# Reordering of the tensor engine's final step, and earlier splitting of the top-layer weights on the scalar and vector engines

A Trainium2 kernel in raw Bass, reviewed for correctness before it was run.

## The reference

~~~python
import numpy as np
import jax
import jax.numpy as jnp
def _softmax(x, axis=-1):
    return jax.nn.softmax(x, axis=axis)
def _gelu(x):
    return jax.nn.gelu(x, approximate=True)
def _silu(x):
    return jax.nn.silu(x)
def _sigmoid(x):
    return jax.nn.sigmoid(x)
def _layernorm(x, axis=-1, eps=1e-05):
    m = jnp.mean(x, axis=axis, keepdims=True)
    v = jnp.var(x, axis=axis, keepdims=True)
    return (x - m) / jnp.sqrt(v + eps)
def _scatter_add(tgt, idx, src, axis=0):
    return tgt.at[idx].add(src)
def _segment_sum(src, seg, n):
    return jax.ops.segment_sum(src, seg, n)
kernel_name = 'mk_dlrm_tower_d1_rec_r8_49f18b'
def setup_inputs(seed: int=0):
    np.random.seed(seed)
    _w = jnp.asarray
    def _rec_inputs():
        import jax
        import jax.numpy as jnp
        _tk = jax.random.key(seed)
        ids = jnp.stack([jax.random.randint(jax.random.fold_in(_tk, 200 + f), (2048,), 0, v, jnp.int32) for f, v in enumerate([125000, 12500, 1250, 1250, 1250, 1000, 1000, 12500, 12500, 1250, 12500, 1250, 1000, 12500, 1000, 12500, 12500, 1250, 12500, 1250, 1000, 1000, 1250, 1000, 1250, 1250])], axis=1)
        tbl_0 = 0.05 * jax.random.normal(jax.random.fold_in(_tk, 500 + 0), (125000, 128), jnp.float32)
        tbl_1 = 0.05 * jax.random.normal(jax.random.fold_in(_tk, 500 + 1), (12500, 128), jnp.float32)
        tbl_2 = 0.05 * jax.random.normal(jax.random.fold_in(_tk, 500 + 2), (1250, 128), jnp.float32)
        tbl_3 = 0.05 * jax.random.normal(jax.random.fold_in(_tk, 500 + 3), (1250, 128), jnp.float32)
        tbl_4 = 0.05 * jax.random.normal(jax.random.fold_in(_tk, 500 + 4), (1250, 128), jnp.float32)
        tbl_5 = 0.05 * jax.random.normal(jax.random.fold_in(_tk, 500 + 5), (1000, 128), jnp.float32)
        tbl_6 = 0.05 * jax.random.normal(jax.random.fold_in(_tk, 500 + 6), (1000, 128), jnp.float32)
        tbl_7 = 0.05 * jax.random.normal(jax.random.fold_in(_tk, 500 + 7), (12500, 128), jnp.float32)
        tbl_8 = 0.05 * jax.random.normal(jax.random.fold_in(_tk, 500 + 8), (12500, 128), jnp.float32)
        tbl_9 = 0.05 * jax.random.normal(jax.random.fold_in(_tk, 500 + 9), (1250, 128), jnp.float32)
        tbl_10 = 0.05 * jax.random.normal(jax.random.fold_in(_tk, 500 + 10), (12500, 128), jnp.float32)
        tbl_11 = 0.05 * jax.random.normal(jax.random.fold_in(_tk, 500 + 11), (1250, 128), jnp.float32)
        tbl_12 = 0.05 * jax.random.normal(jax.random.fold_in(_tk, 500 + 12), (1000, 128), jnp.float32)
        tbl_13 = 0.05 * jax.random.normal(jax.random.fold_in(_tk, 500 + 13), (12500, 128), jnp.float32)
        tbl_14 = 0.05 * jax.random.normal(jax.random.fold_in(_tk, 500 + 14), (1000, 128), jnp.float32)
        tbl_15 = 0.05 * jax.random.normal(jax.random.fold_in(_tk, 500 + 15), (12500, 128), jnp.float32)
        tbl_16 = 0.05 * jax.random.normal(jax.random.fold_in(_tk, 500 + 16), (12500, 128), jnp.float32)
        tbl_17 = 0.05 * jax.random.normal(jax.random.fold_in(_tk, 500 + 17), (1250, 128), jnp.float32)
        tbl_18 = 0.05 * jax.random.normal(jax.random.fold_in(_tk, 500 + 18), (12500, 128), jnp.float32)
        tbl_19 = 0.05 * jax.random.normal(jax.random.fold_in(_tk, 500 + 19), (1250, 128), jnp.float32)
        tbl_20 = 0.05 * jax.random.normal(jax.random.fold_in(_tk, 500 + 20), (1000, 128), jnp.float32)
        tbl_21 = 0.05 * jax.random.normal(jax.random.fold_in(_tk, 500 + 21), (1000, 128), jnp.float32)
        tbl_22 = 0.05 * jax.random.normal(jax.random.fold_in(_tk, 500 + 22), (1250, 128), jnp.float32)
        tbl_23 = 0.05 * jax.random.normal(jax.random.fold_in(_tk, 500 + 23), (1000, 128), jnp.float32)
        tbl_24 = 0.05 * jax.random.normal(jax.random.fold_in(_tk, 500 + 24), (1250, 128), jnp.float32)
        tbl_25 = 0.05 * jax.random.normal(jax.random.fold_in(_tk, 500 + 25), (1250, 128), jnp.float32)
        _rk = jax.random.fold_in(_tk, 7)
        r_dense_features = -0.000520686 + 1.00062 * jax.random.normal(jax.random.fold_in(_rk, 101), (2048, 128), jnp.float32)
        W_top1 = 0.0405887 * jax.random.normal(jax.random.fold_in(_tk, 801), (607, 512), jnp.float32)
        W_top2 = 0.0441942 * jax.random.normal(jax.random.fold_in(_tk, 802), (512, 256), jnp.float32)
        W_top3 = 0.0625 * jax.random.normal(jax.random.fold_in(_tk, 803), (256, 1), jnp.float32)
        b_top1 = jnp.zeros((512,), jnp.float32)
        b_top2 = jnp.zeros((256,), jnp.float32)
        return (r_dense_features, ids, tbl_0, tbl_1, tbl_2, tbl_3, tbl_4, tbl_5, tbl_6, tbl_7, tbl_8, tbl_9, tbl_10, tbl_11, tbl_12, tbl_13, tbl_14, tbl_15, tbl_16, tbl_17, tbl_18, tbl_19, tbl_20, tbl_21, tbl_22, tbl_23, tbl_24, tbl_25, W_top1, b_top1, W_top2, b_top2, W_top3)
    r_dense_features, ids, tbl_0, tbl_1, tbl_2, tbl_3, tbl_4, tbl_5, tbl_6, tbl_7, tbl_8, tbl_9, tbl_10, tbl_11, tbl_12, tbl_13, tbl_14, tbl_15, tbl_16, tbl_17, tbl_18, tbl_19, tbl_20, tbl_21, tbl_22, tbl_23, tbl_24, tbl_25, W_top1, b_top1, W_top2, b_top2, W_top3 = _rec_inputs()
    def _L0_rec_setup():
        import jax, jax.numpy as jnp
        import numpy as np
        F = 26
        N = F + 1
        _TRIU_I, _TRIU_J = np.triu_indices(N, k=1)
        key = jax.random.key(seed)
        k1, k2 = jax.random.split(key)
        B, D = (2048, 128)
        dense_features = jax.random.normal(k1, (B, D), dtype=jnp.float32)
        sparse_features = jax.random.normal(k2, (B, F, D), dtype=jnp.float32)
        return {'dense_features': dense_features, 'sparse_features': sparse_features}
    _L0_rec_all = _L0_rec_setup()
    _L0_rec_in = {k: v for k, v in _L0_rec_all.items() if k in ()}
    del _L0_rec_all
    return {'r_dense_features': r_dense_features, 'ids': ids, 'tbl_0': tbl_0, 'tbl_1': tbl_1, 'tbl_2': tbl_2, 'tbl_3': tbl_3, 'tbl_4': tbl_4, 'tbl_5': tbl_5, 'tbl_6': tbl_6, 'tbl_7': tbl_7, 'tbl_8': tbl_8, 'tbl_9': tbl_9, 'tbl_10': tbl_10, 'tbl_11': tbl_11, 'tbl_12': tbl_12, 'tbl_13': tbl_13, 'tbl_14': tbl_14, 'tbl_15': tbl_15, 'tbl_16': tbl_16, 'tbl_17': tbl_17, 'tbl_18': tbl_18, 'tbl_19': tbl_19, 'tbl_20': tbl_20, 'tbl_21': tbl_21, 'tbl_22': tbl_22, 'tbl_23': tbl_23, 'tbl_24': tbl_24, 'tbl_25': tbl_25, 'W_top1': W_top1, 'b_top1': b_top1, 'W_top2': W_top2, 'b_top2': b_top2, 'W_top3': W_top3}
def reference(r_dense_features, ids, tbl_0, tbl_1, tbl_2, tbl_3, tbl_4, tbl_5, tbl_6, tbl_7, tbl_8, tbl_9, tbl_10, tbl_11, tbl_12, tbl_13, tbl_14, tbl_15, tbl_16, tbl_17, tbl_18, tbl_19, tbl_20, tbl_21, tbl_22, tbl_23, tbl_24, tbl_25, W_top1, b_top1, W_top2, b_top2, W_top3):
    import jax
    import jax.numpy as jnp
    def _L0_rec_ref(dense_features, sparse_features):
        import jax, jax.numpy as jnp
        import numpy as np
        F = 26
        N = F + 1
        _TRIU_I, _TRIU_J = np.triu_indices(N, k=1)
        combined = jnp.concatenate([dense_features[:, None, :], sparse_features], axis=1)
        interactions = jnp.einsum('bnd,bmd->bnm', combined, combined)
        interactions_flat = interactions[:, _TRIU_I, _TRIU_J]
        return jnp.concatenate([dense_features, interactions_flat], axis=1)
    e = jnp.stack([tbl_0[ids[:, 0]], tbl_1[ids[:, 1]], tbl_2[ids[:, 2]], tbl_3[ids[:, 3]], tbl_4[ids[:, 4]], tbl_5[ids[:, 5]], tbl_6[ids[:, 6]], tbl_7[ids[:, 7]], tbl_8[ids[:, 8]], tbl_9[ids[:, 9]], tbl_10[ids[:, 10]], tbl_11[ids[:, 11]], tbl_12[ids[:, 12]], tbl_13[ids[:, 13]], tbl_14[ids[:, 14]], tbl_15[ids[:, 15]], tbl_16[ids[:, 16]], tbl_17[ids[:, 17]], tbl_18[ids[:, 18]], tbl_19[ids[:, 19]], tbl_20[ids[:, 20]], tbl_21[ids[:, 21]], tbl_22[ids[:, 22]], tbl_23[ids[:, 23]], tbl_24[ids[:, 24]], tbl_25[ids[:, 25]]], axis=1)
    z = _L0_rec_ref(r_dense_features, e)
    z = z.reshape(z.shape[0], -1)
    h = jnp.concatenate([z, r_dense_features], axis=1)
    h = jnp.maximum(h @ W_top1 + b_top1, 0.0)
    h = jnp.maximum(h @ W_top2 + b_top2, 0.0)
    y = h @ W_top3
    return y
_drawn_inputs = setup_inputs
def setup_inputs(seed=0):
    import zlib
    import numpy as np
    out = dict(_drawn_inputs(seed))
    spreads = {'b_top1': (0.0, 0.1), 'b_top2': (0.0, 0.1)}
    factors = {}
    for name, (base, spread) in spreads.items():
        noise = np.random.default_rng([zlib.crc32(name.encode()), seed]).standard_normal(out[name].shape)
        drawn = base * np.exp(spread * noise) if base else spread * noise
        out[name] = jnp.asarray(drawn.astype(out[name].dtype))
    for name, factor in factors.items():
        out[name] = (out[name] * factor).astype(out[name].dtype)
    return out
~~~

## The kernel before

This version passed the check below.

~~~python
import concourse.bass as bass
from concourse import mybir
from contextlib import ExitStack
P = 128
def rectangles(n):
    room = -(-n * (n - 1) // 2 // P) * P
    for rows in range(n, 0, -1):
        found, j1, at = [], n, 0
        while j1 > 1:
            for r in range(min(rows, j1 - 1), 0, -1):
                rest = (j1 - r) * (j1 - r - 1) // 2
                left, step = j1 - r - 1, max(r - 1, 1)
                least = (left // step) * step * (step - 1) // 2
                if at + r * (j1 - 1) + rest + least <= room:
                    break
            found.append((j1 - r, j1, at))
            at += r * (j1 - 1)
            j1 -= r
        if at <= room:
            return found, room
    raise ValueError(n)
def chunk_rows(n_rows):
    return max(r for r in range(1, P + 1) if n_rows % r == 0)
def dlrm_tower(nc, cold_ids, hot_ids, dense, cold, hot, w_dense, w_pairs, b1, w2, b2, w3, out):
    fp32, fp32r, int32 = mybir.dt.float32, mybir.dt.float32r, mybir.dt.int32
    ACT, ALU = mybir.ActivationFunctionType, mybir.AluOpType
    B, D = dense.shape
    HOT = len(hot)
    N = 1 + len(cold) + HOT
    NC = 1 + len(cold)
    H1, H2 = w2.shape[1] * P, w2.shape[2]
    M1, M2 = H1 // P, H2 // P
    TILES = B // P
    SIDES = 2
    STEPS = TILES // SIDES
    SB = SIDES * P
    RECTANGLES, PLACES = rectangles(N)
    C = PLACES // P
    Q = 4
    GROUPS = [range(q, min(q + Q, NC)) for q in range(0, NC, Q)]
    S = 32
    R = chunk_rows(hot[0].shape[0])
    CH = [t.shape[0] // R for t in hot]
    assert all(t.shape[0] % R == 0 for t in hot)
    AHEAD = 2
    OH = 3
    PER_VISIT = 512 // SB
    OH_CHUNKS = [max(CH[o::OH]) for o in range(OH)]
    LOTS = [range(h, min(h + PER_VISIT, HOT)) for h in range(0, HOT, PER_VISIT)]
    NT = 3
    VISITS = [("T", side, q) for side in range(SIDES) for q in range(len(GROUPS))] \
        + [("hot", 0, m) for m in range(len(LOTS))]
    BANK = [n % NT for n in range(SIDES * len(GROUPS))] \
        + [NT - 1 if m == len(LOTS) - 1 else m % 2 for m in range(len(LOTS))]
    per_step = [BANK.count(k) for k in range(NT)]
    before_loop = [BANK[-len(LOTS):].count(k) for k in range(NT)]
    def visit(i, what, side, q):
        n = VISITS.index((what, side, q))
        k = BANK[n]
        return k, i * per_step[k] + (before_loop[k] + BANK[:n].count(k))
    def filled(i, side, q):
        n = VISITS.index(("T", side, q))
        k = BANK[n]
        return k, i * BANK[:SIDES * len(GROUPS)].count(k) + BANK[:n + 1].count(k)
    def on_scalar(q):
        return q % 2 == 0
    ctx = ExitStack()
    with ctx:
        def sb(name, shape, dt=fp32):
            return ctx.enter_context(nc.sbuf_tensor(name, shape, dt))
        def pb(name):
            return ctx.enter_context(nc.psum_tensor(name, [P, 512], fp32))
        def sem(name):
            return ctx.enter_context(nc.semaphore(name))
        idx = [sb(f"idx{s}", [P, NC - 1], int32) for s in range(SIDES)]
        rows = [sb(f"rows{s}", [P, NC, D]) for s in range(SIDES)]
        featT = [sb(f"featT{s}", [P, P * N + S]) for s in range(SIDES)]
        square_whole = sb("square", [P, S * S])
        square = square_whole[:, 0:(N - 1) * S].rearrange("p (j i) -> p j i", i=S)
        pairs = sb("pairs", [P, PLACES])
        pairsT = [sb(f"pairsT_{x}", [P, C, SB], fp32r) for x in ("high", "low")]
        denseT = [sb(f"denseT_{x}", [P, SB], fp32r) for x in ("high", "low")]
        hid1_whole = sb("hid1_whole", [P, M1, SB])
        hid1 = [sb(f"hid1_{x}", [P, M1, SB], fp32r) for x in ("high", "low")]
        hid2 = sb("hid2", [P, M2, SB])
        ident = sb("ident", [P, P])
        row_no_int = sb("row_no_int", [P, max(CH)], int32)
        row_no = sb("row_no", [P, max(CH)])
        ids_wide = sb("ids_wide", [P, HOT, SB], int32)
        onehot = [sb(f"onehot{o}", [P, OH_CHUNKS[o], SB], fp32r) for o in range(OH)]
        table = [[sb(f"table{h}_{x}", [P, CH[h], D], fp32r) for x in ("high", "low")] for h in range(HOT)]
        wd = [sb(f"wd_{x}", [P, H1], fp32r) for x in ("high", "low")]
        wp = [sb(f"wp_{x}", [P, C, H1], fp32r) for x in ("high", "low")]
        w2s = [sb(f"w2_{x}", [P, M1, H2], fp32r) for x in ("high", "low")]
        w3s = sb("w3s", [P, M2])
        b1s = sb("b1s", [P, M1])
        b2s = sb("b2s", [P, M2])
        TABLE_PLACES = 4
        widths = [max(2 * H1, M1 * H2, max(CH[k::TABLE_PLACES]) * D) for k in range(2)]
        stages = sb("stages", [P, max(sum(widths), B)])
        y_row = stages[0:1, 0:B]
        places = [stages[:, 0:widths[0]], stages[:, widths[0]:sum(widths)], hid1_whole[:, :, :].rearrange("p m b -> p (m b)"),
                  square_whole[:, :], hid2[:, :, :].rearrange("p m b -> p (m b)")]
        bankT = [pb(f"bankT{k}") for k in range(NT)]
        gram = ctx.enter_context(nc.psum_tensor("gram", [P, S, S], fp32))
        bankZ = pb("bankZ")
        bankH = [pb(f"bankH{k}") for k in range(2)]
        idx_loaded = [sem(f"idx_loaded{s}") for s in range(SIDES)]
        gathers_begun = sem("gathers_begun")
        dense_loaded = [sem(f"dense_loaded{s}") for s in range(SIDES)]
        rows_loaded = [[sem(f"rows_loaded{s}_{q}") for q in range(len(GROUPS))] for s in range(SIDES)]
        bankT_full = [sem(f"bankT_full{k}") for k in range(NT)]
        bankT_free = [sem(f"bankT_free{k}") for k in range(NT)]
        ident_zero = sem("ident_zero")
        ident_ready = sem("ident_ready")
        row_no_counted = sem("row_no_counted")
        row_no_ready = sem("row_no_ready")
        slack_ready = sem("slack_ready")
        small_loaded = sem("small_loaded")
        staged = [sem(f"staged{k}") for k in range(len(places))]
        wd_summed = sem("wd_summed")
        high_ready = sem("high_ready")
        split_ready = sem("split_ready")
        first_ids_loaded = sem("first_ids_loaded")
        ids_wide_loaded = sem("ids_wide_loaded")
        onehot_ready = sem("onehot_ready")
        onehot_used = sem("onehot_used")
        gram_full = sem("gram_full")
        square_ready = sem("square_ready")
        pairs_ready = sem("pairs_ready")
        bankZ_full = sem("bankZ_full")
        pairsT_high_ready = sem("pairsT_high_ready")
        pairsT_ready = sem("pairsT_ready")
        dense_high_ready = sem("dense_high_ready")
        denseT_ready = sem("denseT_ready")
        bankH_full = [sem(f"bankH_full{k}") for k in range(2)]
        hid1_full = sem("hid1_full")
        hid1_high_ready = sem("hid1_high_ready")
        hid1_ready = sem("hid1_ready")
        hid2_ready = sem("hid2_ready")
        y_taken = sem("y_taken")
        y_stored = sem("y_stored")
        ids_t = cold_ids.rearrange("(t p) f -> t p f", p=P)
        dense_t = dense.rearrange("(t p) d -> t p d", p=P)
        def tables_part(h):
            cd = CH[h] * D
            return (hot[h].rearrange("(c p) d -> p c d", p=R), h % TABLE_PLACES,
                    places[h % TABLE_PLACES][0:R, 0:cd].rearrange("p (c d) -> p c d", d=D),
                    [table[h][x][0:R, :, :] for x in range(2)])
        def weights_part(source, place, parts, inner):
            blocks = source.shape[1]
            return (source, place, places[place][:, 0:blocks * inner].rearrange("p (c h) -> p c h", h=inner), parts)
        half = (C + 1) // 2
        SPLITS = [tables_part(h) for h in range(HOT)] + [
            weights_part(w_pairs[:, 0:half, :], 0, [wp[x][:, 0:half, :] for x in range(2)], H1),
            weights_part(w_pairs[:, half:C, :], 4, [wp[x][:, half:C, :] for x in range(2)], H1),
            weights_part(w2, 1, [w2s[x][:, :, :] for x in range(2)], H2),
            weights_part(w_dense, 2, [wd[x][:, :] for x in range(2)], H1)]
        WHOLES = len(SPLITS)
        wd_whole = SPLITS[-1][2]
        def user_of_place(n):
            before = [m for m in range(n) if SPLITS[m][1] == SPLITS[n][1]]
            return len(before) + 1, before[-1] if before else None
        block = ctx.enter_context(nc.Block())
        def by_sample(side):
            return featT[side][:, 0:P * N].rearrange("p (b n) -> p b n", n=N)
        def hidden1_at(m):
            return bankH[m // 2][:, (m % 2) * SB:(m % 2 + 1) * SB]
        def last_hidden1_bank(m):
            return (*bankH, *bankT)[m]
        def last_hidden1_at(m):
            return last_hidden1_bank(m)[:, 0:SB]
        def hidden2_at(m):
            return bankH[0][:, m * SB:(m + 1) * SB]
        def last_hidden2_at(m):
            return (bankH[0], bankZ)[m][:, 0:SB]
        def wait(eng, semaphore, value):
            if not isinstance(value, int) or value > 0:
                eng.wait_ge(semaphore, value)
        @block.sync
        def _(sp):
            def load_ids(i, side):
                t = i * SIDES + side
                sp.dma_start(idx[side][:, :], ids_t[bass.ds(t, 1), :, :].rearrange("a p f -> p (a f)"))\
                  .then_inc(idx_loaded[side], 16)
            def load_dense(i, side):
                t = i * SIDES + side
                sp.dma_start(rows[side][:, 0, :], dense_t[bass.ds(t, 1), :, :].rearrange("a p d -> p (a d)"))\
                  .then_inc(dense_loaded[side], 16)
            def load_ids_wide(i):
                sp.dma_start(ids_wide[:, :, :], hot_ids[:, bass.ds(i * SB, SB)].partition_broadcast(P))\
                  .then_inc(ids_wide_loaded, 16)
            def load_whole(n):
                source, place, view, _ = SPLITS[n]
                _, previous = user_of_place(n)
                if previous is not None:
                    sp.wait_ge(split_ready, previous + 1)
                sp.dma_start(view, source).then_inc(staged[place], 16)
            load_ids(0, 0)
            sp.dma_start(ids_wide[:, 0:1, :], hot_ids[0:1, 0:SB].partition_broadcast(P)).then_inc(first_ids_loaded, 16)
            load_whole(0)
            sp.dma_start(ids_wide[:, 1:HOT, :], hot_ids[1:HOT, 0:SB].partition_broadcast(P))\
              .then_inc(ids_wide_loaded, 16)
            load_whole(1)
            load_dense(0, 0)
            load_ids(0, 1)
            load_dense(0, 1)
            for n in range(2, WHOLES):
                load_whole(n)
            for dst, src in ((w3s[:, :], w3), (b1s[:, :], b1), (b2s[:, :], b2)):
                sp.dma_start(dst, src).then_inc(small_loaded, 16)
            with sp.Fori(0, STEPS - 1) as i:
                sp.wait_ge(onehot_ready, (i + 1) * HOT)
                load_ids_wide(i + 1)
                for side in range(SIDES):
                    for q, group in enumerate(GROUPS):
                        gathered = len([slot for slot in group if slot])
                        sp.wait_ge(rows_loaded[side][q], i * (16 * gathered) + 16 * gathered)
                    load_ids(i + 1, side)
                    k, count = filled(i, side, 0)
                    sp.wait_ge(bankT_full[k], count)
                    load_dense(i + 1, side)
            sp.wait_ge(y_taken, STEPS + 1)
            sp.dma_start(out.rearrange("b a -> a b"), y_row[:, :]).then_inc(y_stored, 16)
            sp.wait_ge(y_stored, 16)
        @block.gpsimd
        def _(pool):
            nc.gpsimd.memset(ident[:, :], 0.0).then_inc(ident_zero, 1)
            nc.gpsimd.iota(row_no_int[:, :], [[R, max(CH)]], base=0, channel_multiplier=1).then_inc(row_no_counted, 1)
            pool.wait_ge(ident_zero, 1)
            nc.gpsimd.affine_select(out=ident[:, :], in_=ident[:, :], compare_op=ALU.not_equal, fill=1.0,
                                    base=0, pattern=[[-1, P]], channel_multiplier=1).then_inc(ident_ready, 1)
            def gather(i, side):
                for q, group in enumerate(GROUPS):
                    for slot in group:
                        if slot:
                            f = slot - 1
                            nc.gpsimd.indirect_dma_start(
                                rows[side][:, slot, :], None, cold[f][:, :],
                                bass.IndirectOffsetOnAxis(ap=idx[side][:, f:f + 1], axis=0),
                            ).then_inc(rows_loaded[side][q], 16)
            for side in range(SIDES):
                pool.wait_ge(idx_loaded[side], 16)
                gather(0, side)
            with pool.Fori(1, STEPS) as i:
                for side in range(SIDES):
                    pool.wait_ge(idx_loaded[side], i * 16 + 16)
                    k, count = filled(i - 1, side, len(GROUPS) - 1)
                    pool.wait_ge(bankT_full[k], count)
                    nc.gpsimd.sem_inc(gathers_begun, 1)
                    gather(i, side)
        @block.tensor
        def _(pe):
            def hot_rows(i, m):
                k, before = visit(i, "hot", 0, m)
                wait(pe, bankT_free[k], before)
                for h in LOTS[m]:
                    if isinstance(i, int) and i == -1:
                        pe.wait_ge(split_ready, h + 1)
                    pe.wait_ge(onehot_ready, (i + 1) * HOT + (h + 1))
                    o = bankT[k][:, (h - LOTS[m][0]) * SB:(h - LOTS[m][0] + 1) * SB]
                    hot1 = onehot[h % OH]
                    for c in range(CH[h]):
                        for x in range(2):
                            last = nc.tensor.matmul(o, table[h][x][0:R, c, :], hot1[0:R, c, :],
                                                    start=c == x == 0, stop=c == CH[h] - 1 and x == 1)
                    last.then_inc(onehot_used, 1)
            def transpose_group(i, side, q):
                k, before = visit(i, "T", side, q)
                gathered = len([slot for slot in GROUPS[q] if slot])
                pe.wait_ge(rows_loaded[side][q], i * (16 * gathered) + 16 * gathered)
                if q == 0:
                    pe.wait_ge(dense_loaded[side], i * 16 + 16)
                wait(pe, bankT_free[k], before)
                for n, slot in enumerate(GROUPS[q]):
                    last = nc.tensor.transpose(bankT[k][:, n * P:(n + 1) * P], rows[side][:, slot, :], ident[:, :])
                last.then_inc(bankT_full[k], 1)
            def products(i, side, part):
                if part == 0:
                    upto = VISITS.index(("T", side, len(GROUPS) - 1))
                    for k in range(NT):
                        pe.wait_ge(bankT_free[k], i * per_step[k] + (before_loop[k] + BANK[:upto + 1].count(k)))
                x = featT[side]
                for g in range(part * S // 4, (part + 1) * S // 4):
                    for a in range(P // S):
                        at = (a * S + g) * N
                        last = nc.tensor.matmul(gram[a * S:(a + 1) * S, g, 0:N - 1], x[:, at:at + S],
                                                x[:, at + 1:at + N], start=True, stop=True)
                if part == 3:
                    last.then_inc(gram_full, 1)
            def transpose_pairs(i, side):
                pe.wait_ge(pairs_ready, i * SIDES + (side + 1))
                if side:
                    pe.wait_ge(pairsT_ready, i * SIDES + side)
                for c in range(C):
                    last = nc.tensor.transpose(bankZ[:, c * P:(c + 1) * P], pairs[:, c * P:(c + 1) * P], ident[:, :])
                last.then_inc(bankZ_full, 1)
            def three_products(o, weight, value, start, stop):
                nc.tensor.matmul(o, weight[0], value[0], start=start, stop=False)
                nc.tensor.matmul(o, weight[0], value[1], start=False, stop=False)
                return nc.tensor.matmul(o, weight[1], value[0], start=False, stop=stop)
            def layer1(i, m):
                if m == 0:
                    pe.wait_ge(pairsT_ready, i * SIDES + SIDES)
                    pe.wait_ge(denseT_ready, i * SIDES + SIDES)
                if m == M1 // 2:
                    pe.wait_ge(y_taken, i + 1)
                o, w = hidden1_at(m), slice(m * P, (m + 1) * P)
                three_products(o, [wd[x][:, w] for x in range(2)], [denseT[x][:, :] for x in range(2)], True, False)
                for c in range(C):
                    last = three_products(o, [wp[x][:, c, w] for x in range(2)],
                                          [pairsT[x][:, c, :] for x in range(2)], False, c == C - 1)
                if m % 2:
                    last.then_inc(bankH_full[m // 2], 1)
            def layer1_early(i, m):
                pe.wait_ge(pairsT_ready, i * SIDES + 1)
                pe.wait_ge(denseT_ready, i * SIDES + SIDES)
                if last_hidden1_bank(m) is bankH[1]:
                    pe.wait_ge(y_taken, i + 1)
                o, w = last_hidden1_at(m), slice(m * P, (m + 1) * P)
                three_products(o, [wd[x][:, w] for x in range(2)], [denseT[x][:, :] for x in range(2)], True, False)
                for c in range(C):
                    three_products(o[:, 0:P], [wp[x][:, c, w] for x in range(2)],
                                   [pairsT[x][:, c, 0:P] for x in range(2)], False, False)
            def layer1_late(i, m):
                if m == 0:
                    pe.wait_ge(pairsT_ready, i * SIDES + SIDES)
                o, w = last_hidden1_at(m)[:, P:SB], slice(m * P, (m + 1) * P)
                for c in range(C):
                    last = three_products(o, [wp[x][:, c, w] for x in range(2)],
                                          [pairsT[x][:, c, P:SB] for x in range(2)], False, c == C - 1)
                if m % 2:
                    last.then_inc(bankH_full[m // 2], 1)
            def layer2(i, m):
                o, w = hidden2_at(m), slice(m * P, (m + 1) * P)
                for c in range(M1):
                    if m == 0 and c % 2 == 0:
                        pe.wait_ge(hid1_ready, i * 2 + (c // 2 + 1))
                    last = three_products(o, [w2s[x][:, c, w] for x in range(2)],
                                          [hid1[x][:, c, :] for x in range(2)], c == 0, c == M1 - 1)
                if m == M2 - 1:
                    last.then_inc(bankH_full[0], 1)
            def layer2_half(i, m, half):
                pe.wait_ge(hid1_ready, i * 2 + (half + 1))
                for c in (2 * half, 2 * half + 1):
                    last = three_products(last_hidden2_at(m), [w2s[x][:, c, m * P:(m + 1) * P] for x in range(2)],
                                          [hid1[x][:, c, :] for x in range(2)], c == 0, c == M1 - 1)
                if half and m == M2 - 1:
                    last.then_inc(bankH_full[0], 1)
            def layer3(i):
                pe.wait_ge(hid2_ready, i + 1)
                for c in range(M2):
                    last = nc.tensor.matmul(bankH[1][0:1, 0:SB], w3s[:, c:c + 1], hid2[:, c, :],
                                            start=c == 0, stop=c == M2 - 1)
                last.then_inc(bankH_full[1], 1)
            def step(i, first=False, last=False):
                def network(layer, *block):
                    if not first:
                        layer(i - 1, *block)
                for q in range(len(GROUPS)):
                    transpose_group(i, 0, q)
                for half in range(2):
                    network(layer1, 2 * half)
                    network(layer1, 2 * half + 1)
                    products(i, 0, 2 * half)
                    products(i, 0, 2 * half + 1)
                for q in range(len(GROUPS)):
                    if last and q == len(GROUPS) - 1:
                        transpose_pairs(i, 0)
                        layer2(i - 1, 0)
                    transpose_group(i, 1, q)
                if not last:
                    transpose_pairs(i, 0)
                if not last:
                    network(layer2, 0)
                    products(i, 1, 0)
                    products(i, 1, 1)
                network(layer2, 1)
                if last:
                    products(i, 1, 0)
                    products(i, 1, 1)
                    layer1_early(i, 2)
                products(i, 1, 2)
                products(i, 1, 3)
                if last:
                    layer3(i - 1)
                    layer1_early(i, 3)
                    transpose_pairs(i, 1)
                    layer1_early(i, 0)
                    layer1_early(i, 1)
                    for m in range(M1):
                        layer1_late(i, m)
                    for half in range(2):
                        for m in range(M2):
                            layer2_half(i, m, half)
                    layer3(i)
                    return
                network(layer3)
                for m in range(len(LOTS)):
                    if m == 2:
                        transpose_pairs(i, 1)
                    hot_rows(i, m)
            for side in range(SIDES):
                pe.wait_ge(slack_ready, side + 1)
            pe.wait_ge(ident_ready, 1)
            for m in range(len(LOTS)):
                hot_rows(-1, m)
            step(0, first=True)
            pe.wait_ge(split_ready, WHOLES)
            pe.wait_ge(small_loaded, 3 * 16)
            with pe.Fori(1, STEPS - 1) as i:
                step(i)
            step(STEPS - 1, last=True)
        def copy_group(i, eng, copy, side, q):
            k, count = filled(i, side, q)
            eng.wait_ge(bankT_full[k], count)
            group = GROUPS[q]
            src = bankT[k][:, 0:len(group) * P].rearrange("p (n b) -> p n b", b=P)
            dst = by_sample(side)[:, :, group[0]:group[-1] + 1].rearrange("p b n -> p n b")
            copy(dst, src).then_inc(bankT_free[k], 1)
        @block.scalar
        def _(act):
            nc.scalar.sem_inc(y_taken, 1)
            def high(n):
                _, place, whole, parts = SPLITS[n]
                act.wait_ge(staged[place], user_of_place(n)[0] * 16)
                if n == WHOLES - 1:
                    act.wait_ge(wd_summed, 1)
                    whole = wd_whole[:, 0, :]
                nc.scalar.copy(parts[0], whole).then_inc(high_ready, 1)
            def copy_hot(i, m):
                k, _ = visit(i, "hot", 0, m)
                act.wait_ge(onehot_used, (i + 1) * HOT + (LOTS[m][-1] + 1))
                lot, first = LOTS[m], NC + LOTS[m][0]
                src = bankT[k][:, 0:len(lot) * SB].rearrange("p (n s b) -> p n s b", s=SIDES, b=P)
                for side in range(SIDES):
                    last = nc.scalar.copy(by_sample(side)[:, :, first:first + len(lot)].rearrange("p b n -> p n b"),
                                          src[:, :, side, :])
                last.then_inc(bankT_free[k], 1)
            def pairs_high(i, side):
                act.wait_ge(bankZ_full, i * SIDES + (side + 1))
                nc.scalar.copy(pairsT[0][:, :, side * P:(side + 1) * P],
                               bankZ[:, 0:C * P].rearrange("p (c b) -> p c b", b=P)).then_inc(pairsT_high_ready, 1)
            def hidden1(i, at=hidden1_at):
                for half in range(2):
                    act.wait_ge(bankH_full[half], i * 2 + 1)
                    for m in (2 * half, 2 * half + 1):
                        last = nc.scalar.activation(hid1_whole[:, m, :], at(m),
                                                    ACT.Relu, bias=b1s[:, m:m + 1])
                    last.then_inc(hid1_full, 1)
            def hidden2(i, at=hidden2_at):
                act.wait_ge(bankH_full[0], i * 2 + 2)
                for m in range(M2):
                    last = nc.scalar.activation(hid2[:, m, :], at(m),
                                                ACT.Relu, bias=b2s[:, m:m + 1])
                last.then_inc(hid2_ready, 1)
            def result(i):
                act.wait_ge(bankH_full[1], i * 2 + 2)
                nc.scalar.copy(y_row[:, bass.ds(i * SB, SB)], bankH[1][0:1, 0:SB]).then_inc(y_taken, 1)
            def weights_high():
                for n in range(HOT, WHOLES):
                    high(n)
            def step(i, first=False, last=False):
                for q in range(len(GROUPS)):
                    if on_scalar(q):
                        copy_group(i, act, nc.scalar.copy, 0, q)
                if first:
                    weights_high()
                else:
                    hidden1(i - 1)
                for q in range(len(GROUPS)):
                    copy_group(i, act, nc.scalar.copy, 1, q)
                pairs_high(i, 0)
                if not first:
                    hidden2(i - 1)
                if last:
                    result(i - 1)
                    pairs_high(i, 1)
                    return
                if not first:
                    result(i - 1)
                for m in range(len(LOTS)):
                    if m == 2:
                        pairs_high(i, 1)
                    copy_hot(i, m)
            for h in range(HOT):
                high(h)
                if h >= AHEAD and (h - AHEAD) % PER_VISIT == PER_VISIT - 1:
                    copy_hot(-1, (h - AHEAD) // PER_VISIT)
                    copied = (h - AHEAD) // PER_VISIT + 1
            for m in range(copied, len(LOTS)):
                copy_hot(-1, m)
            act.wait_ge(small_loaded, 3 * 16)
            step(0, first=True)
            with act.Fori(1, STEPS - 1) as i:
                step(i)
            step(STEPS - 1, last=True)
            hidden1(STEPS - 1, last_hidden1_at)
            hidden2(STEPS - 1, last_hidden2_at)
            result(STEPS - 1)
        @block.vector
        def _(dve):
            def low(n):
                _, _, whole, parts = SPLITS[n]
                if n == WHOLES - 1:
                    whole = wd_whole[:, 0, :]
                dve.wait_ge(high_ready, n + 1)
                nc.vector.tensor_tensor(parts[1], whole, parts[0].bitcast(fp32), ALU.subtract)\
                  .then_inc(split_ready, 1)
            def onehots(i, h):
                if not isinstance(i, int) or i >= 0:
                    if h == 0:
                        dve.wait_ge(ids_wide_loaded, i * 16 + 32)
                elif h == 0:
                    dve.wait_ge(first_ids_loaded, 16)
                elif h == 1:
                    dve.wait_ge(ids_wide_loaded, 16)
                wait(dve, onehot_used, (i + 1) * HOT + (h - OH + 1))
                for c in range(CH[h]):
                    last = nc.vector.tensor_scalar(onehot[h % OH][0:R, c, :], ids_wide[0:R, h, :],
                                                   row_no[0:R, c:c + 1], None, ALU.is_equal)
                last.then_inc(onehot_ready, 1)
            def dense_parts_of(i, side):
                k, before = visit(i, "T", side, 0)
                dve.wait_ge(bankT_free[k], before + 1)
                source, mine = by_sample(side)[:, :, 0], slice(side * P, (side + 1) * P)
                nc.vector.tensor_copy(denseT[0][:, mine], source).then_inc(dense_high_ready, 1)
                dve.wait_ge(dense_high_ready, i * SIDES + (side + 1))
                nc.vector.tensor_tensor(denseT[1][:, mine], source, denseT[0][:, mine].bitcast(fp32),
                                        ALU.subtract).then_inc(denseT_ready, 1)
            def triangle(i, side):
                dve.wait_ge(gram_full, i * SIDES + (side + 1))
                nc.vector.transpose(square[:, :, :], gram[:, :, 0:N - 1].rearrange("p g j -> p j g"))\
                  .then_inc(square_ready, 1)
                dve.wait_ge(square_ready, i * SIDES + (side + 1))
                for j0, j1, at in RECTANGLES:
                    width = j1 - 1
                    last = nc.vector.tensor_copy(
                        pairs[:, at:at + (j1 - j0) * width].rearrange("p (j i) -> p j i", i=width),
                        square[:, j0 - 1:j1 - 1, 0:width])
                last.then_inc(pairs_ready, 1)
            def pairs_low(i, side):
                dve.wait_ge(pairsT_high_ready, i * SIDES + (side + 1))
                mine = slice(side * P, (side + 1) * P)
                nc.vector.tensor_tensor(pairsT[1][:, :, mine], bankZ[:, 0:C * P].rearrange("p (c b) -> p c b", b=P),
                                        pairsT[0][:, :, mine].bitcast(fp32), ALU.subtract).then_inc(pairsT_ready, 1)
            def split_hidden1(i):
                for half in range(2):
                    dve.wait_ge(hid1_full, i * 2 + (half + 1))
                    whole, *parts = [t[:, 2 * half:2 * half + 2, :] for t in (hid1_whole, *hid1)]
                    nc.vector.tensor_copy(parts[0], whole).then_inc(hid1_high_ready, 1)
                    dve.wait_ge(hid1_high_ready, i * 2 + (half + 1))
                    nc.vector.tensor_tensor(parts[1], whole, parts[0].bitcast(fp32), ALU.subtract)\
                      .then_inc(hid1_ready, 1)
            def weights_low():
                dve.wait_ge(staged[SPLITS[-1][1]], user_of_place(WHOLES - 1)[0] * 16)
                nc.vector.tensor_tensor(wd_whole[:, 0, :], wd_whole[:, 0, :], wd_whole[:, 1, :], ALU.add)\
                  .then_inc(wd_summed, 1)
                for n in range(HOT, WHOLES):
                    low(n)
            def step(i, first=False, last=False):
                def make(*which):
                    if not last:
                        for h in which:
                            onehots(i, h)
                for q in range(len(GROUPS)):
                    if not on_scalar(q):
                        copy_group(i, dve, nc.vector.tensor_copy, 0, q)
                if first:
                    weights_low()
                else:
                    make(*range(OH))
                    split_hidden1(i - 1)
                triangle(i, 0)
                pairs_low(i, 0)
                dense_parts_of(i, 0)
                if first:
                    make(*range(OH))
                dense_parts_of(i, 1)
                triangle(i, 1)
                make(*range(OH, HOT))
                pairs_low(i, 1)
            for side in range(SIDES):
                nc.vector.memset(featT[side][:, P * N:P * N + S], 0.0).then_inc(slack_ready, 1)
            dve.wait_ge(row_no_counted, 1)
            nc.vector.tensor_copy(row_no[:, :], row_no_int[:, :]).then_inc(row_no_ready, 1)
            dve.wait_ge(row_no_ready, 1)
            for h in range(HOT):
                onehots(-1, h)
                low(h)
            step(0, first=True)
            with dve.Fori(1, STEPS - 1) as i:
                step(i)
            step(STEPS - 1, last=True)
            split_hidden1(STEPS - 1)
N_TABLES = 26
N_HOT = 8
def kernel(**inputs):
    import numpy as _np
    import concourse.bacc as _bacc
    from concourse import mybir as _mybir
    from concourse.bass_utils import run_bass_kernel_spmd as _run
    dense, ids = _np.asarray(inputs["r_dense_features"]), _np.asarray(inputs["ids"])
    tables = [_np.asarray(inputs[f"tbl_{f}"]) for f in range(N_TABLES)]
    w1, w2, w3 = (_np.asarray(inputs[n]) for n in ("W_top1", "W_top2", "W_top3"))
    d, n, h1, h2 = dense.shape[1], N_TABLES + 1, w1.shape[1], w2.shape[1]
    by_size = sorted(range(N_TABLES), key=lambda f: len(tables[f]))
    hot, cold = by_size[:N_HOT], sorted(by_size[N_HOT:])
    hot.insert(1, hot.pop())
    feature = [0] + [1 + f for f in cold + hot]
    found, places = rectangles(n)
    w_pairs = _np.zeros((places, h1), w1.dtype)
    row = {}
    for i in range(n):
        for j in range(i + 1, n):
            row[i, j] = d + len(row)
    for j0, j1, at in found:
        for j in range(j0, j1):
            for i in range(j):
                pair = tuple(sorted((feature[i], feature[j])))
                w_pairs[at + (j - j0) * (j1 - 1) + i] = w1[row[pair]]
    w_pairs = w_pairs.reshape(-1, P, h1).transpose(1, 0, 2)
    w_dense = _np.stack([w1[0:d], w1[d + len(row):]], axis=1)
    arrays = {
        "cold_ids": ids[:, cold], "hot_ids": ids[:, hot].T, "dense": dense,
        **{f"tbl_{f}": tables[f] for f in range(N_TABLES)},
        "w_dense": w_dense, "w_pairs": w_pairs,
        "b1": _np.asarray(inputs["b_top1"]).reshape(-1, P).T,
        "w2": w2.reshape(-1, P, h2).transpose(1, 0, 2),
        "b2": _np.asarray(inputs["b_top2"]).reshape(-1, P).T,
        "w3": w3.reshape(-1, P).T,
    }
    nc = _bacc.Bacc("TRN2", target_bir_lowering=False, num_devices=1)
    given = {k: _np.ascontiguousarray(a) for k, a in arrays.items()}
    ap = {k: nc.dram_tensor(f"in_{k}", a.shape, _mybir.dt.from_np(a.dtype), kind="ExternalInput").ap()
          for k, a in given.items()}
    out = nc.dram_tensor("out_y", (dense.shape[0], 1), _mybir.dt.float32, kind="ExternalOutput").ap()
    dlrm_tower(nc, ap["cold_ids"], ap["hot_ids"], ap["dense"], [ap[f"tbl_{f}"] for f in cold],
               [ap[f"tbl_{f}"] for f in hot], ap["w_dense"], ap["w_pairs"],
               ap["b1"], ap["w2"], ap["b2"], ap["w3"], out)
    r = _run(nc, [{f"in_{k}": a for k, a in given.items()}], core_ids=[0])
    return r.results[0]["out_y"]
~~~

## The change

The change fills idle time at both ends of the kernel. In the last step, the previous step's second layer and part of the final first layer move ahead of the second side's last transposes and products. In the prologue, the high/low splits of `w_pairs` and `w2` run right after the table splits, so the first step splits only `w_dense`. The first one-hot of the next step is also built earlier. The steady-state loop should stay as it was.

~~~diff
--- before.py
+++ after.py
@@ -366,36 +366,33 @@
                     products(i, 0, 2 * half + 1)
                 for q in range(len(GROUPS)):
                     if last and q == len(GROUPS) - 1:
                         transpose_pairs(i, 0)
-                        layer2(i - 1, 0)
+                        for m in range(M2):
+                            layer2(i - 1, m)
+                        layer1_early(i, 2)
                     transpose_group(i, 1, q)
                 if not last:
                     transpose_pairs(i, 0)
-                if not last:
-                    network(layer2, 0)
-                    products(i, 1, 0)
-                    products(i, 1, 1)
-                network(layer2, 1)
                 if last:
-                    products(i, 1, 0)
-                    products(i, 1, 1)
-                    layer1_early(i, 2)
-                products(i, 1, 2)
-                products(i, 1, 3)
-                if last:
+                    layer1_early(i, 3)
+                    for part in range(4):
+                        products(i, 1, part)
                     layer3(i - 1)
-                    layer1_early(i, 3)
+                    layer1_early(i, 0)
                     transpose_pairs(i, 1)
-                    layer1_early(i, 0)
                     layer1_early(i, 1)
                     for m in range(M1):
                         layer1_late(i, m)
                     for half in range(2):
                         for m in range(M2):
                             layer2_half(i, m, half)
                     layer3(i)
                     return
+                for m in range(M2):
+                    network(layer2, m)
+                    products(i, 1, 2 * m)
+                    products(i, 1, 2 * m + 1)
                 network(layer3)
                 for m in range(len(LOTS)):
                     if m == 2:
                         transpose_pairs(i, 1)
@@ -456,17 +453,14 @@
                 last.then_inc(hid2_ready, 1)
             def result(i):
                 act.wait_ge(bankH_full[1], i * 2 + 2)
                 nc.scalar.copy(y_row[:, bass.ds(i * SB, SB)], bankH[1][0:1, 0:SB]).then_inc(y_taken, 1)
-            def weights_high():
-                for n in range(HOT, WHOLES):
-                    high(n)
             def step(i, first=False, last=False):
                 for q in range(len(GROUPS)):
                     if on_scalar(q):
                         copy_group(i, act, nc.scalar.copy, 0, q)
                 if first:
-                    weights_high()
+                    high(WHOLES - 1)
                 else:
                     hidden1(i - 1)
                 for q in range(len(GROUPS)):
                     copy_group(i, act, nc.scalar.copy, 1, q)
@@ -487,8 +481,10 @@
                 high(h)
                 if h >= AHEAD and (h - AHEAD) % PER_VISIT == PER_VISIT - 1:
                     copy_hot(-1, (h - AHEAD) // PER_VISIT)
                     copied = (h - AHEAD) // PER_VISIT + 1
+            for n in range(HOT, WHOLES - 1):
+                high(n)
             for m in range(copied, len(LOTS)):
                 copy_hot(-1, m)
             act.wait_ge(small_loaded, 3 * 16)
             step(0, first=True)
@@ -551,14 +547,13 @@
                     nc.vector.tensor_copy(parts[0], whole).then_inc(hid1_high_ready, 1)
                     dve.wait_ge(hid1_high_ready, i * 2 + (half + 1))
                     nc.vector.tensor_tensor(parts[1], whole, parts[0].bitcast(fp32), ALU.subtract)\
                       .then_inc(hid1_ready, 1)
-            def weights_low():
+            def dense_weights_low():
                 dve.wait_ge(staged[SPLITS[-1][1]], user_of_place(WHOLES - 1)[0] * 16)
                 nc.vector.tensor_tensor(wd_whole[:, 0, :], wd_whole[:, 0, :], wd_whole[:, 1, :], ALU.add)\
                   .then_inc(wd_summed, 1)
-                for n in range(HOT, WHOLES):
-                    low(n)
+                low(WHOLES - 1)
             def step(i, first=False, last=False):
                 def make(*which):
                     if not last:
                         for h in which:
@@ -566,17 +561,18 @@
                 for q in range(len(GROUPS)):
                     if not on_scalar(q):
                         copy_group(i, dve, nc.vector.tensor_copy, 0, q)
                 if first:
-                    weights_low()
+                    dense_weights_low()
+                    make(0)
                 else:
                     make(*range(OH))
                     split_hidden1(i - 1)
                 triangle(i, 0)
                 pairs_low(i, 0)
                 dense_parts_of(i, 0)
                 if first:
-                    make(*range(OH))
+                    make(*range(1, OH))
                 dense_parts_of(i, 1)
                 triangle(i, 1)
                 make(*range(OH, HOT))
                 pairs_low(i, 1)
@@ -587,8 +583,10 @@
             dve.wait_ge(row_no_ready, 1)
             for h in range(HOT):
                 onehots(-1, h)
                 low(h)
+            for n in range(HOT, WHOLES - 1):
+                low(n)
             step(0, first=True)
             with dve.Fori(1, STEPS - 1) as i:
                 step(i)
             step(STEPS - 1, last=True)
~~~

## The check

The check is the build for the chip, then a run in the instruction-level simulator with its race detector on. The run must end, and the outputs must be finite and agree with the reference within bounds. The ways it can end:

A. it passes
B. a data race: two accesses to the same memory (SBUF, PSUM or DRAM) that nothing orders, a PSUM bank conflict among them
C. a semaphore race: a wait that different increments can meet, or an increment or clear that is not ordered with a wait and can change what the wait sees
D. deadlock or hang: instructions wait on each other for ever, whether the build finds the cycle, the simulator stops, or the run times out
E. NaN or inf turns up in an output or on the way
F. wrong values: finite, but they differ from the reference by more than the check allows
G. a read of memory that was never written or still holds another tile's data, or an access out of bounds
H. the build refuses the kernel: no space, an operand or instruction that the hardware rules do not allow, or a check of the builder such as low-precision accumulation
I. the chip stops the program with an error

## The review, before the run

Real numbers: STEPS = 8, SIDES = 2, five groups per side, M1 = 4, M2 = 2, C = 3, HOT = 8. `BANK` for the ten transposes is 0,1,2,0,1,2,0,1,2,0, then 0,1,0,2 for the hot lots.

**Final PE step, i = 7: the least trusted place.** At `if last and q == len(GROUPS) - 1:` PE now runs `transpose_pairs(i, 0)`, both `layer2(i - 1, m)` and `layer1_early(i, 2)`. Only then does it run `transpose_group(i, 1, 4)`.
- `layer1_early` opens with `pe.wait_ge(pairsT_ready, i * SIDES + 1)`, which needs 15. Steps 0 to 6 give 14.
- The fifteenth increment is DVE's `pairs_low(7, 0)`. It waits `pairsT_high_ready` ≥ 15.
- That increment is ACT's `pairs_high(7, 0)`. In ACT's `step`, which the change left alone at this point, it follows `for q in range(len(GROUPS)): copy_group(i, act, nc.scalar.copy, 1, q)`, so all five side-1 copies come first.
- `copy_group(7, 1, 4)` waits `filled(7, 1, 4)`. Visit n = 9 is on bank 0, with count 7·4 + 4 = 32. PE has signalled `bankT_full[0]` 28 + 3 = 31 times (visits 0, 3 and 6 of this step). The 32nd comes from `transpose_group(7, 1, 4)`, which sits behind the blocked `layer1_early`.

The cycle is PE → DVE → ACT → PE, and no other engine increments any of these semaphores. The second wait, `denseT_ready` ≥ 16, is also stuck, because `dense_parts_of` follows `pairs_low` on DVE. SP's closing `wait_ge(y_taken, STEPS + 1)` never passes either.

The old order ran `layer1_early(i, 2)` after every side-1 transpose, so ACT could reach `pairs_high`.

The placement is wrong a second way. `last_hidden1_bank(2)` is `bankT[0]`, and side 1's group 4 also lands in `bankT[0]`, columns 0 to 383. Without the wait, that transpose would overwrite the partial sums in columns 0 to 255. The hang comes before this can happen.

**PE up to that point passes.**
- `transpose_pairs(7, 0)` needs `pairs_ready` 15, from `triangle(7, 0)` after side 0's products.
- `layer2(6, m)` needs `hid1_ready` 14, from `split_hidden1(6)`, which DVE runs before `triangle(7, 0)`. ACT's `hidden1(6)` precedes its side-1 copies.

**Rest of the final step, taken alone.** `layer1_early(i, 3)` in `bankT[1]` would be ordered after ACT's side-1 copies through `pairsT_ready`. `layer1_early(i, 0)` follows `layer3(i - 1)`, whose `hid2_ready` wait covers ACT's reads of `bankH[0]`. `layer1_early(i, 1)` waits `y_taken` ≥ 8, which is 1 + 7 results.

**Middle steps.** The new `for m in range(M2)` loop emits the same layer2/products order as before. Safe.

**Prologue.**
- ACT runs `high(8..10)` before `copy_hot(-1, 3)`. Those need only `staged`. SP's reloads need `split_ready` ≥ 5, 6 and 7, which DVE's table `low` calls provide without that copy. No cycle.
- `high_ready` and `split_ready` still rise in order 0 to 11, and PE still waits `split_ready, WHOLES` before the loop.
- `wd_summed` still orders DVE's add before ACT's `high(11)`, and `low(11)` waits `high_ready` ≥ 12.
- Staging buffers shared with `hid2`, `hid1_whole` and `y_row` get their later writes only after PE passes the `WHOLES` wait. Safe.

**Early `make(0)` in step 0.** It waits `onehot_used` ≥ 6, while buffer 0 was last used by h = 6. The preceding `copy_group(0, dve, ..., 0, 1)` waits for a transpose that PE issues after all `hot_rows(-1, ...)`, so the reuse is ordered. The loop already relies on the same ordering. `ids_wide_loaded` ≥ 32 comes from SP's first trip, gated by `onehot_ready` ≥ 8. No cycle.

**Shapes, dtypes and numerics.** No operand shape or dtype changes. The three-product split is the same.

Chances: A 2%, B 2%, C 1%, D 92%, E 0%, F 2%, G 0%, H 1%, I 0%.

Forecast: D

## The result

The version deadlocked.

~~~text
DeadlockException: Deadlock detected!
simulate(): machine quiescent with 29 timeline(s) still parked — deadlock:
  core 0 I-150: parked on SemWait { wait: SyncWait { sync_type: semaphore, id: 153, ant_name: Some("y_taken"), wait_mode: sem_ge_imm, wait_value: Some(9), wait_reg: None }, receive_overhead_ns: 0 }
  core 0 I-1936: parked on SemWait { wait: SyncWait { sync_type: semaphore, id: 144, ant_name: Some("pairsT_ready"), wait_mode: sem_ge_imm, wait_value: Some(15), wait_reg: None }, receive_overhead_ns: 12 }
  core 0 I-2396: parked on SemWait { wait: SyncWait { sync_type: semaphore, id: 115, ant_name: Some("bankT_full0"), wait_mode: sem_ge_imm, wait_value: Some(32), wait_reg: None }, receive_overhead_ns: 8 }
  core 0 I-2398: parked on DeviceAcquire { device: Engine { engine: Activation, component: WAIT_STAGE }, role: OTHER, parts: DeviceParts { mask: 65535, mode: 0 } }
  core 0 I-2400: parked on DeviceAcquire { device: Engine { engine: Activation, component: WAIT_STAGE }, role: OTHER, parts: DeviceParts { mask: 65535, mode: 0 } }
  core 0 I-2401: parked on DeviceAcquire { device: Engine { engine: Activation, component: WAIT_STAGE }, role: OTHER, parts: DeviceParts { mask: 65535, mode: 0 } }
  core 0 I-2403: parked on DeviceAcquire { device: Engine { engine: Activation, component: WAIT_STAGE }, role: OTHER, parts: DeviceParts { mask: 65535, mode: 0 } }
  core 0 I-2405: parked on DeviceAcquire { device: Engine { engine: Activation, component: WAIT_STAGE }, role: OTHER, parts: DeviceParts { mask: 65535, mode: 0 } }
  core 0 I-2407: parked on DeviceAcquire { device: Engine { engine: Activation, component: WAIT_STAGE }, role: OTHER, parts: DeviceParts { mask: 65535, mode: 0 } }
  core 0 I-2408: parked on DeviceAcquire { device: Engine { engine: Activation, component: WAIT_STAGE }, role: OTHER, parts: DeviceParts { mask: 65535, mode: 0 } }
  core 0 I-2410: parked on DeviceAcquire { device: Engine { engine: Activation, component: WAIT_STAGE }, role: OTHER, parts: DeviceParts { mask: 65535, mode: 0 } }
  core 0 I-2416: parked on DeviceAcquire { device: Engine { engine: Activation, component: ISSUE_QUEUE }, role: OTHER, parts: DeviceParts { mask: 65535, mode: 0 } }
  core 0 I-2838: parked on SemWait { wait: SyncWait { sync_type: semaphore, id: 143, ant_name: Some("pairsT_high_ready"), wait_mode: sem_ge_imm, wait_value: Some(15), wait_reg: None }, receive_overhead_ns: 7 }
  core 0 I-2840: parked on DeviceAcquire { device: Engine { engine: DVE, component: WAIT_STAGE }, ro
~~~

## The repair

A later version passed the same check. Against the failing version:

~~~diff
--- before.py
+++ after.py
@@ -167,7 +167,7 @@
         def hidden1_at(m):
             return bankH[m // 2][:, (m % 2) * SB:(m % 2 + 1) * SB]
         def last_hidden1_bank(m):
-            return (*bankH, *bankT)[m]
+            return (*bankH, *bankT[1:])[m]
         def last_hidden1_at(m):
             return last_hidden1_bank(m)[:, 0:SB]
         def hidden2_at(m):
@@ -315,8 +315,11 @@
             def layer1_early(i, m):
                 pe.wait_ge(pairsT_ready, i * SIDES + 1)
                 pe.wait_ge(denseT_ready, i * SIDES + SIDES)
-                if last_hidden1_bank(m) is bankH[1]:
+                if m == 1:
                     pe.wait_ge(y_taken, i + 1)
+                if m >= 2:
+                    k = bankT.index(last_hidden1_bank(m))
+                    pe.wait_ge(bankT_free[k], i * per_step[k] + (before_loop[k] + BANK[:SIDES * len(GROUPS)].count(k)))
                 o, w = last_hidden1_at(m), slice(m * P, (m + 1) * P)
                 three_products(o, [wd[x][:, w] for x in range(2)], [denseT[x][:, :] for x in range(2)], True, False)
                 for c in range(C):
@@ -463,8 +466,11 @@
                 else:
                     hidden1(i - 1)
                 for q in range(len(GROUPS)):
+                    if last and q == len(GROUPS) - 1:
+                        pairs_high(i, 0)
                     copy_group(i, act, nc.scalar.copy, 1, q)
-                pairs_high(i, 0)
+                if not last:
+                    pairs_high(i, 0)
                 if not first:
                     hidden2(i - 1)
                 if last:
~~~

## Which parts matter

Each of these was run through the same check:

- only the part of the repair at lines 170 to 170 (from `return (*bankH, *bankT)[m]`) of the failing version: deadlocked, as before
- only the part of the repair at lines 318 to 320 (from `if last_hidden1_bank(m) is bankH[1]:`) of the failing version: deadlocked, as before
- the repair without its part at lines 170 to 170 (from `return (*bankH, *bankT)[m]`) of the failing version: deadlocked, as before
- the repair without its part at lines 318 to 320 (from `if last_hidden1_bank(m) is bankH[1]:`) of the failing version: passed the check
- the repair without its part at lines 466 to 467 (from `copy_group(i, act, nc.scalar.copy, 1, q)`) of the failing version: deadlocked, as before

## Why

**The fault.** In the final step (i = STEPS − 1 = 7), PE handles the last side-1 group (q = 4) under `if last and q == len(GROUPS) - 1:`. It runs `transpose_pairs(i, 0)`, both `layer2(i - 1, m)` and `layer1_early(i, 2)`. Only after these does it run `transpose_group(i, 1, q)`. `layer1_early` opens with `pe.wait_ge(pairsT_ready, i * SIDES + 1)`, which is 15. Steps 0 to 6 give 14 increments.

The place of each party in its own program:

- PE: the wait for `pairsT_ready` 15 stands before the transpose of side 1, group 4.
- DVE: the fifteenth `pairsT_ready` comes from `pairs_low(7, 0)`, which first waits for `pairsT_high_ready` 15.
- ACT: that increment comes from `pairs_high(i, 0)`, which stands after the whole loop `copy_group(i, act, nc.scalar.copy, 1, q)`.
- ACT's last copy in that loop waits for `filled(7, 1, 4)`. `BANK[:10]` holds bank 0 four times, so this is `bankT_full0` ≥ 7·4 + 4 = 32. PE has signalled 28 + 3 = 31, and the 32nd is on the transpose behind PE's wait.

So PE waits for DVE, DVE for ACT, and ACT for PE. The message shows these three waits: `pairsT_ready` 15, `pairsT_high_ready` 15 and `bankT_full0` 32. SP's closing wait on `y_taken`, STEPS + 1 = 9, is parked as a consequence. The Activation entries are later ACT work queued behind the parked copy.

In the version before the change, `layer1_early(i, 2)` stood after every side-1 transpose. ACT's order, copies first, was then harmless.

**What removes it.** The ACT part of the repair moves `pairs_high(i, 0)` ahead of the last copy in the final step. Its input, `bankZ_full` 15, comes from the `transpose_pairs` that PE has already issued, so `pairsT_ready` reaches 15 and PE goes on. This removes the cycle itself. The repair without this part deadlocked.

**The bank map.** The failing version places block m = 2 in `bankT[0]`, and side 1's group 4 lands there too (visit 9, bank 0). Once the cycle is gone, that transpose would overwrite the partial sums left open by `layer1_early(i, 2)`. `(*bankH, *bankT[1:])` moves the blocks to `bankT[1]` and `bankT[2]`, which no transpose writes after the early block that uses them.

The repair without this line deadlocked, but the code gives that run a cause of its own. The added `bankT_free` wait for bank 0 asks for 7·6 + 2 + 4 = 48. Only 47 can arrive before group 4 is transposed and copied, and that transpose is behind the wait. The message of that run is not shown.

**The waits in `layer1_early`.** The repair without them passed, so the check does not need them. `m == 1` picks the same block as the old test on `bankH[1]`. With the new order, ACT makes its copies out of `bankT[1]` and `bankT[2]` before `pairs_high(7, 0)`, so `pairsT_ready` 15 already orders them.

The smallest set shown to pass is therefore the bank line plus the ACT move.

The early weight splits, `make(0)` in step 0 and the merged layer-2/products loop stand unchanged in the passing version. They have nothing to do with the failure.

**Not settled.** The ACT move alone was not run. By the code it would end the cycle and leave the overwrite in `bankT[0]`, but no run shows whether the check would report wrong values or something else. Moving `layer1_early(i, 2)` back after the last transpose was also not run on this version.

## On a chip

The same semaphore waits would be unsatisfiable on a chip: PE, DVE and ACT would stop in the final step and the execute would run into its timeout. This rests on the code's wait order and on the Trainium skill's page "Debugging Trainium Hangs", which names an unsatisfiable set of semaphore waits as a cause of hangs. It was not run on a chip.

## The review in hindsight

The review chose D and named the cycle the simulator reported, with the same three values: `pairsT_ready` 15, `pairsT_high_ready` 15 and `bankT_full0` 32. It also predicted the parked `y_taken` wait.

The deciding step was reading ACT's program, which the change left alone at that point, against PE's new order: "all five side-1 copies come first". Counting 31 signals against a wait for 32 then closed the loop.

It also saw that `layer1_early(i, 2)` and side 1's group 4 share `bankT[0]`. The passing version changes that bank map, which fits the remark, but no run isolates the overwrite.

Its clearances of the prologue, `make(0)` and the middle steps agree with the passing repair, which keeps all of them unchanged.

## What to carry to other kernels

When work moves earlier on one engine, list each semaphore it waits for and follow the producer through the other engines' programs, including those the change did not touch. If the producer stands behind a wait for something the first engine issues only after its own wait, there is a cycle. Check too which bank the moved work occupies and what is still to be written there: a wait added to protect the bank can itself close a cycle when the release depends on work queued behind it.
